# A change to a kernel

A Trainium2 kernel in raw Bass. Each change is traced through the code before it is run; then its result is given, and at the end why.

## The kernel

This version passes the check below. Parts that the changes do not touch are left out, as marked.

~~~python
from contextlib import ExitStack
import concourse.bass as bass
from concourse import mybir
F32, F16, BF16, I32 = mybir.dt.float32, mybir.dt.float16, mybir.dt.bfloat16, mybir.dt.int32
ALU = mybir.AluOpType
ACT = mybir.ActivationFunctionType
AX = mybir.AxisListType
P = 128
B, S, D = 128, 128, 256
H = 16
HD = D // H
F = 1024
G = 4
NG = B // G
T = G * S
KT = D // P
FT = F // P
PAIRS = H // 2
HALF = 64
# ... lines 20 to 23 left out
BLOCKS = S // VW
WS = 8.0
# ... lines 26 to 28 left out
GAMMA_EPS = 1e-6
MASKED = 1e-9
NEG = -1e30
HI, LO = 0, 1
# ... lines 33 to 39 stand in the diff
    def __init__(self, x, ctx, mask, sWq, sbq, sWk, sbk, sWv, sbv, sWo, sbo,
                 xWq, xbq, xWk, xbk, xWv, xbv, xWo, xbo, Wfc, lnw, lnb, Wp):
# ... lines 42 to 45 left out
        self.Wfc, self.lnw, self.lnb, self.Wp = Wfc, lnw, lnb, Wp
# ... lines 47 to 54 stand in the diff
        self.s2B = sb("s2B", [P, D])
        self.c2B = sb("c2B", [P, D])
        self.ident = sb("ident", [P, P])
# ... lines 58 to 69 left out
def allocators(nc, stack, program):
    sb = lambda name, shape, dt=F32: stack.enter_context(nc.sbuf_tensor(name, shape, dt))
    ps = lambda name, shape, dt=F32: stack.enter_context(nc.psum_tensor(name, shape, dt))
    sem = lambda name: program.enter_context(nc.semaphore(name))
    return sb, ps, sem
def wait(engine, sem, count):
    if not isinstance(count, int) or count > 0:
        engine.wait_ge(sem, count)
# ... lines 78 to 100 stand in the diff
            mlp.unrolled(sp, lambda i: mlp.sync(sp, i))
            mlp.await_stores(sp)
# ... lines 103 to 111 stand in the diff
        @block.scalar
        def _(act):
# ... lines 114 to 123 stand in the diff
        @block.vector
        def _(dve):
# ... lines 126 to 170 stand in the diff
        ones = sb("ones", [P, P])
        asum = sb("asum", [P, 2])
        thr = sb("thr", [P, 2])
        nthr = sb("nthr", [P, 2])
        cntW = sb("cntW", [P, 1])
        imask = sb("imask", [P, S], I32)
# ... lines 177 to 208 stand in the diff
                act.dma_start(bcol[:, n], b.rearrange("(m p) -> p m", p=P), allow_slow_non_contiguous=True).then_inc(bias_in, 16)
            for n, b in enumerate(ins.v_biases):
# ... lines 211 to 217 stand in the diff
                nc.gpsimd.memset(t[:, :], 0.0).then_inc(zeroed, 1)
# ... lines 219 to 223 left out
            nc.gpsimd.memset(ones[:, :], 1.0).then_inc(zeroed, 1)
# ... lines 225 to 228 left out
            for r in range(2):
                if r:
                    pool.wait_ge(consts, 3)
                nc.gpsimd.affine_select(out=sh.sel[:, :, :], in_=sh.sel[:, :, :], compare_op=ALU.not_equal, fill=SHIFT,
                                        base=-(HALF * r + STEP - 1), pattern=[[-2 * STEP, FT // 2], [-STEP * FT, KT]],
                                        channel_multiplier=1).then_inc(consts, 1)
        def turn_weights(pe):
            pe.wait_ge(consts, 2)
# ... lines 237 to 243 stand in the diff
                elif n == 7:
                    pe.wait_ge(bv_split, 2)
                pe.wait_ge(w_in[n], 16)
                for mt in range(KT):
                    for kt in range(KT):
# ... lines 249 to 259 stand in the diff
            for n, w in enumerate(ORDER):
                act.wait_ge(w_T, n + 1)
                nc.scalar.activation(WT[:, w, HI], bank[:, TURN[n], :].rearrange("p (k o) -> p k o", k=KT),
                                     ACT.Copy, scale=WS).then_inc(w_hi, 1)
            act.wait_ge(w_lo, 1)
        def mask_parts(dve):
            dve.wait_ge(mask_in, 16)
# ... lines 267 to 272 left out
            for n in range(2):
                half = slice(HALF * n, HALF * (n + 1))
                nc.vector.tensor_copy(maskc2[:, n], maskc[:, half].unsqueeze(1).broadcast_to([P, 2, HALF]))
                nc.vector.tensor_copy(ident2[:, n], ident[:, half].unsqueeze(1).broadcast_to([P, 2, HALF])).then_inc(dup_done, 1)
# ... lines 277 to 280 left out
        def weights_low(dve):
# ... lines 282 to 288 stand in the diff
                    for o in range(2):
# ... lines 290 to 293 left out
                        last.then_inc(order_done, 1)
                if n == 6:
# ... lines 296 to 298 left out
                    last.then_inc(bv_split, 1)
                    dve.wait_ge(bv_split, 1)
                    for c in range(2 * KT):
                        last = nc.vector.tensor_tensor(bvB[:, LO, c], bank[:, TURN[7], c:c + 1].broadcast_to([P, P]), bvB[:, HI, c], ALU.subtract)
                    last.then_inc(bv_split, 1)
                dve.wait_ge(w_hi, n + 1)
# ... lines 305 to 312 stand in the diff
                half = slice(HALF * n, HALF * (n + 1))
                for h in range(2):
                    nc.vector.tensor_copy(pick[half, h, HALF * h:HALF * (h + 1)], ident[half, half])
            dve.wait_ge(cnt_done, 1)
            nc.vector.tensor_scalar(mfloor[:, :], cntW[:, :], 0.0, NEG, ALU.is_le, ALU.mult).then_inc(cnt_done, 1)
            for jq in range(4):
                for block in range(BLOCKS):
                    nc.vector.tensor_scalar(cntL[VW * jq:VW * (jq + 1), block:block + 1], cntW[VW * block:VW * (block + 1), :], WS, None,
# ... lines 321 to 326 stand in the diff
                for h in range(2):
# ... lines 328 to 351 stand in the diff
            nc.tensor.transpose(bank[:, 5, 0:S], maskc[:, :], ident[:, :])
            for n, (rows, cols) in enumerate(((ident2, maskc), (maskc2, ident))):
                for h in range(2):
                    at = (2 * n + h) * S
                    last = nc.tensor.matmul(bank[:, 4, at:at + S], rows[:, h].rearrange("p a c -> p (a c)"), cols[:, :], start=True, stop=True)
# ... lines 357 to 425 stand in the diff
    def __init__(self, cross, g, n):
        self.cross, self.g, self.n, self.k = cross, g, n, n // 2
        self.wq, self.wk, self.wv, self.wo = range(4 if cross else 0, 8 if cross else 4)
# ... lines 429 to 432 left out
        self.src = sb(n + "_src", [P, G, D])
# ... lines 434 to 439 left out
        self.xb = sb(n + "_xb", [P, 2, G, D])
# ... lines 441 to 445 left out
        self.loaded = sem(n + "_loaded")
        self.stats_done = sem(n + "_stats_done")
        self.moments = sem(n + "_moments")
        self.var_ready = sem(n + "_var_ready")
        self.rstd_ready = sem(n + "_rstd_ready")
        self.nmean_ready = sem(n + "_nmean_ready")
        self.nmr_ready = sem(n + "_nmr_ready")
        self.xn_ready = sem(n + "_xn_ready")
        self.xb_ready = sem(n + "_xb_ready")
# ... lines 455 to 459 left out
        self.qk_lo = sem(n + "_qk_lo")
# ... lines 461 to 482 left out
def attention(nc, program, ins, sh, x1_dram, x2_dram, prep):
    x_groups = ins.x.rearrange("(n b) s d -> n s b d", b=G)
# ... lines 485 to 493 left out
    with ExitStack() as stack:
        sb, ps, sem = allocators(nc, stack, program)
# ... lines 496 to 501 stand in the diff
        odd_stk = sb("odd_stk", [P, 2, 2, FT // 2, KT, T], F16)
        even.stk, odd.stk = even_stk, odd_stk
        att = sb("att", [P, KT, T])
# ... lines 505 to 516 stand in the diff
        pbank = ps("product_bank", [P, 2, 512])
# ... lines 518 to 524 left out
        def stored_by(job):
            return stored if job.cross else x1_stored
# ... lines 527 to 532 stand in the diff
        def slots(program, first, last):
            for n in range(first, last):
                program(Slot(n))
        def stacked_by(count):
            return 16 * (STACK_DMAS * count + min(count, 2))
        def stack_rows(sp, ch, job, block):
            ring = job.k % 2
            parts, done, count = ((slice(1, 3), ch.qk_hi, 4), (slice(0, 3, 2), ch.qk_lo, 2), (slice(1, 4, 2), ch.qk_lo, 4))[block]
            sp.wait_ge(done, 4 * job.k + count)
            for j in range(FT // 2):
                rows = slice(2 * HD * j, 2 * HD * (j + 1))
                sp.dma_start(ch.stk[block::STEP, ring, :, j], qk[rows, parts]).then_inc(ch.stacked, 16)
            if block == 0:
# ... lines 546 to 552 stand in the diff
                             transpose=True).then_inc(done, 16)
# ... lines 554 to 569 left out
            def load():
                if s.load:
                    source = (x1_groups if s.load.cross else x_groups)[s.load.g]
                    if s.load.cross:
                        sp.wait_ge(x1_stored, 16 * (s.load.g + 1))
                    wait(sp, a.xb_ready, s.load.k)
                    sp.dma_start(a.src[:, :, :], source).then_inc(a.loaded, 16)
# ... lines 577 to 586 left out
            def maxima():
                if s.max:
                    sp.wait_ge(a.mT_out, s.max.k + 1)
                    sp.dma_start(a.stk[STEP - 1::2 * STEP, s.max.k % 2, 0].rearrange("p j k t -> p (j k) t"),
                                 a.negmT[:, :].unsqueeze(1).broadcast_to([H, FT, T])).then_inc(a.m_in, 16)
            turn_context()
            stacks(0)
            stacks(1)
# ... lines 595 to 603 stand in the diff
                pool.wait_ge(hi_ready, count)
                nc.gpsimd.tensor_tensor(out, src, hi, ALU.subtract).then_inc(lo_ready, 1)
# ... lines 606 to 611 left out
            def low_norm():
                if s.norm:
                    low(xs[:, LO], xn[:, :, :], xs[:, HI], a.xs_hi, a.xs_lo, s.norm.k + 1)
            def residual():
# ... lines 616 to 627 stand in the diff
                    nc.gpsimd.tensor_tensor(a.xb[:, s.norm.k % 2], a.src[:, :, :], bias, ALU.add).then_inc(a.xb_ready, 1)
            def deviations():
                if s.mom:
                    pool.wait_ge(b.moments, s.mom.k + 1)
                    nc.gpsimd.tensor_tensor(b.ve[:, :], b.mv[:, :, 1], sh.eps[:, :], ALU.add).then_inc(b.var_ready, 1)
                    nc.gpsimd.tensor_tensor(b.nmean[:, :], b.mv[:, :, 0], sh.mone[:, :].broadcast_to([P, G]), ALU.mult).then_inc(b.nmean_ready, 1)
                    pool.wait_ge(b.var_ready, s.mom.k + 1)
                    wait(pool, b.xn_ready, s.mom.k)
                    nc.gpsimd.tensor_tensor(b.rstd[:, :], b.ve[:, :], sh.mhalf[:, :], ALU.pow).then_inc(b.rstd_ready, 1)
                    pool.wait_ge(b.nmean_ready, s.mom.k + 1)
                    pool.wait_ge(b.rstd_ready, s.mom.k + 1)
                    nc.gpsimd.tensor_tensor(b.nmr[:, :], b.nmean[:, :], b.rstd[:, :], ALU.mult).then_inc(b.nmr_ready, 1)
            low_context()
# ... lines 641 to 647 stand in the diff
            act = nc.scalar
# ... lines 649 to 652 left out
            def tile(n):
                if s.proj:
# ... lines 655 to 657 left out
                    act.activation(qk[:, 1 + n // 2, n % 2], pbank[:, n % 2], ACT.Identity,
                                   bias=sh.bcol[:, 2 * s.proj.which + n // 2, n % 2:n % 2 + 1]).then_inc(b.qk_hi, 1)
# ... lines 660 to 736 left out
            values_out(1)
# ... lines 738 to 746 stand in the diff
                    g, eight = divmod(m, 2)
                    dve.tensor_reduce(a.mx[:, g * H:(g + 1) * H].rearrange("p (r e j) -> p r e j", r=2, e=2)[:, :, eight],
                                      sbank[:, :, :].rearrange("p r (j k) -> p r j k", j=4), AX.X, ALU.max).then_inc(a.max_done, 1)
            def tile(n):
                if s.proj:
                    dve.wait_ge(b.qk_hi, 4 * s.proj.k + n + 1)
# ... lines 753 to 767 left out
            def outputs(ch, job, qd):
# ... lines 769 to 789 left out
                kt, side = divmod(qd, 2)
                to = att[:, kt].rearrange("p (b t c) -> p b t c", b=G, t=BLOCKS)[:, :, :, HD * side:HD * (side + 1)]
# ... lines 792 to 796 left out
            def negate():
                if s.max:
                    dve.wait_ge(a.max_done, 8 * s.max.k + 8)
                    if s.max.cross:
                        dve.scalar_tensor_tensor(a.negm[:, :], a.mx[:, :], sh.mfloor[:, :], sh.mshift[:, :].broadcast_to([P, G * H]), ALU.max, ALU.mult).then_inc(a.negm_ready, 1)
                    else:
                        dve.tensor_tensor(a.negm[:, :], a.mx[:, :], sh.mshift[:, :].broadcast_to([P, G * H]), ALU.mult).then_inc(a.negm_ready, 1)
            def masked_arguments():
# ... lines 805 to 822 stand in the diff
            else:
                masked_values()
                outputs(a, s.out, 3)
# ... lines 826 to 851 stand in the diff
                for h in range(2):
# ... lines 853 to 906 left out
            def tile(n):
                if s.proj is None:
                    return
                k = s.proj.k
# ... lines 911 to 917 stand in the diff
                    elif s.max:
                        pe.wait_ge(a.qk_lo, 4 * s.max.k + 4)
                else:
                    pe.wait_ge(b.qk_lo, 4 * k + n - 1)
                if n == 2 and s.proj.cross:
                    pe.wait_ge(c_turned, 16 * (s.proj.g + 1))
# ... lines 924 to 991 left out
            tile(3)
# ... lines 993 to 998 stand in the diff
            products(0, 1)
# ... lines 1000 to 1013 left out
            masked_values()
# ... lines 1015 to 1020 stand in the diff
            sp.wait_ge(primed, count)
        def prime_queries(dve, ch, ring, consts):
            dve.wait_ge(consts, 4)
            dve.tensor_copy(ch.stk[:, ring, 1], sh.sel[:, :, :].unsqueeze(3).broadcast_to([P, FT // 2, KT, T])).then_inc(primed, 1)
        def prime_values(dve, ch):
# ... lines 1026 to 1037 stand in the diff
    STEPS = 2 * G
    TURN_BANK = (0, 1, 2, 0, 1, 2, 0, 1)
    with ExitStack() as stack:
        sb, ps, sem = allocators(nc, stack, program)
        src = sb("ffn_src", [P, 2, G, D])
# ... lines 1043 to 1056 left out
        hnmr = sb("hnmr", [P, G])
# ... lines 1058 to 1068 stand in the diff
        xhi_ready, xlo_ready, x_turned = sem("ffn_xhi_ready"), sem("ffn_xlo_ready"), sem("ffn_x_turned")
# ... lines 1070 to 1163 left out
        def dve_body(i):
# ... lines 1165 to 1172 left out
            for half in range(2):
                k = 2 * i + half
                n, q, f = k + 1, k - 1, k - 2
                for s in range(STEPS):
# ... lines 1177 to 1206 left out
                    if s > 3 and here(n + 1):
                        if s == 4:
                            dve.wait_ge(loaded[half], 16 * ((n + 1) // 2 + 1) if isinstance(n, int) else 16 * (i + 2))
                        dve.bn_stats(stats[:, s - 4], src[:, half, s - 4]).then_inc(stats_done, 1)
        def pe_body(i):
            pe = nc.tensor
            def second(q, t):
                pe.wait_ge(glo_ready, 8 * q + t + 1)
                for b in range(G):
# ... lines 1216 to 1222 stand in the diff
            for half in range(2):
                k = 2 * i + half
                n, q, f = k + 1, k - 1, k - 2
                for s in range(STEPS):
                    if here(q):
                        if s == 0:
                            pe.wait_ge(hid_ready, 8 * (q + 1))
                        wait(pe, glo_ready, 8 * q + s - (2 if s > 2 else (5 if s == 2 else 1)))
# ... lines 1231 to 1233 left out
                    if s == 0 and here(f):
                        second(f, FT - 1)
# ... lines 1236 to 1246 stand in the diff
                        for t in ((), (), (0,), (1,), (2,), (3,), (4,), (5, 6))[s]:
                            second(q, t)
        def load_first(sp):
# ... lines 1250 to 1255 stand in the diff
            for i in range(1, NG // 2 + 1):
# ... lines 1257 to 1260 left out
        part = Program()
        part.steps, part.unrolled, part.load_first, part.await_stores = steps, unrolled, load_first, await_stores
        part.sync, part.gpsimd, part.scalar, part.vector, part.tensor = sp_body, pool_body, act_body, dve_body, pe_body
# ... lines 1264 to 1282 left out
~~~

## The check

Each version is built for the chip and then run in the instruction-level simulator with its race detector on. The run must end, and the outputs must be finite and agree with the reference within bounds. A version can fail by a data race, a semaphore race, a deadlock, NaN or inf, wrong values, a read of memory that it has not written, or a refusal by the build. The simulator fills memory that was never written with NaN and refuses most reads of bytes that still belong to an earlier tile.

## Change 1, to the kernel above

~~~diff
--- before.py
+++ after.py
@@ -33,7 +33,8 @@
 SPLITS = ((HI, HI), (LO, HI), (HI, LO))
 SQ, SK, SV, SO, XQ, XK, XV, XO = range(8)
 STACK_DMAS = 3 * FT // 2 + 1
-PREPARED = 29600
+PREPARED = 33775
+PREPARED_LATE = 528
 LEAD = 6
 CTX_RINGS = 3
 class Inputs:
@@ -47,8 +48,6 @@
 class Shared:
     def __init__(self, sb):
         self.WT = sb("WT", [P, 8, 2, KT, D], F16)
-        self.wfcT = sb("wfcT", [P, KT, F], F16)
-        self.wpT = sb("wpT", [P, FT, D], F16)
         self.bcol = sb("bcol", [P, 4, KT])
         self.boB = sb("boB", [P, 2, D])
         self.lnwc = sb("lnwc", [P, FT])
@@ -78,23 +77,32 @@
 def decoder_layer_kernel(nc, ins, out):
     x1_dram = nc.dram_tensor("x1_scratch", (B, S, D), F32, kind="Internal").ap()
     x2_dram = nc.dram_tensor("x2_scratch", (B, S, D), F32, kind="Internal").ap()
+    wfc_dram = nc.dram_tensor("wfc_scratch", (P, KT * F), F16, kind="Internal").ap()
+    wp_dram = nc.dram_tensor("wp_scratch", (P, FT * D), F16, kind="Internal").ap()
     with ExitStack() as stack, nc.Block() as block:
         sb, _, _ = allocators(nc, stack, stack)
         sh = Shared(sb)
-        prep = setup(nc, stack, ins, sh)
+        prep = setup(nc, stack, ins, sh, wfc_dram, wp_dram)
         att = attention(nc, stack, ins, sh, x1_dram, x2_dram, prep)
-        mlp = ffn(nc, stack, sh, x2_dram, out, att)
+        mlp = ffn(nc, stack, sh, x2_dram, out, att, wfc_dram, wp_dram)
         LAST = 2 * NG
         @block.sync
         def _(sp):
             att.load_first(sp)
-            prep.load_weights(sp)
-            att.slots(lambda s: att.sync(sp, s), -3, -1)
+            prep.load_weights(sp, 0, 2)
+            att.slots(lambda s: att.sync(sp, s), -3, -2)
+            prep.load_weights(sp, 2, 8)
+            att.slots(lambda s: att.sync(sp, s, loads=False), -2, -1)
+            prep.load_ffn(sp)
             att.await_primed(sp, 1)
-            att.slots(lambda s: att.sync(sp, s), -1, 0)
+            att.slots(lambda s: att.sync(sp, s, loads=False), -1, 0)
+            att.load_second(sp)
             att.await_primed(sp, 8)
+            att.slots(lambda s: att.sync(sp, s, prep.turn_made), 0, 1)
+            att.slots(lambda s: att.sync(sp, s), 1, 2)
+            prep.store_made(sp)
             att.load_context(sp)
-            att.slots(lambda s: att.sync(sp, s), 0, LAST)
+            att.slots(lambda s: att.sync(sp, s), 2, LAST)
             mlp.load_first(sp)
             mlp.sync(sp, -1)
             att.slots(lambda s: att.sync(sp, s), LAST, LAST + 2)
@@ -103,9 +111,8 @@
         @block.gpsimd
         def _(pool):
             prep.constants(pool)
-            att.slots(lambda s: att.gpsimd(pool, s), -3, -2)
-            att.slots(lambda s: att.gpsimd(pool, s, prep.bo_done), -2, -1)
-            att.slots(lambda s: att.gpsimd(pool, s), -1, LAST)
+            att.slots(lambda s: att.gpsimd(pool, s, prep.bo_done), -3, 0)
+            att.slots(lambda s: att.gpsimd(pool, s), 0, LAST)
             mlp.gpsimd(-1)
             att.slots(lambda s: att.gpsimd(pool, s), LAST, LAST + 2)
             mlp.steps(pool, mlp.gpsimd)
@@ -114,10 +121,11 @@
             prep.load_small(act)
             att.slots(att.scalar, -3, -1)
             prep.weights_high(act)
+            att.slots(att.scalar, -1, 0)
             prep.magnitudes(act)
-            att.slots(att.scalar, -1, 0)
+            att.slots(att.scalar, 0, 1)
             prep.projection_out(act)
-            att.slots(att.scalar, 0, LAST)
+            att.slots(att.scalar, 1, LAST)
             mlp.scalar(-1)
             att.slots(att.scalar, LAST, LAST + 2)
             mlp.steps(act, mlp.scalar)
@@ -126,45 +134,45 @@
             att.prime_queries(dve, att.even, 0, prep.consts)
             att.slots(att.vector, -3, -2)
             prep.mask_parts(dve)
+            att.prime_queries(dve, att.odd, 0, prep.consts)
             att.slots(att.vector, -2, -1)
             prep.weights_low(dve)
-            prep.ternary(dve)
-            att.slots(att.vector, -1, 0)
+            att.slots(lambda s: att.vector(s, late=True), -1, 0)
+            prep.bias_out(dve)
+            prep.mask_out(dve)
+            att.prime_values(dve, att.even)
+            att.prime_queries(dve, att.even, 1, prep.consts)
+            att.prime_values(dve, att.odd)
+            att.prime_queries(dve, att.odd, 1, prep.consts)
+            att.slots(lambda s: att.vector(s, prep.ternary, first=True), 0, 1)
+            att.slots(lambda s: att.vector(s, prep.tables_out), 1, 2)
             prep.mask_tables(dve)
-            prep.tables(dve)
-            prep.ternary_out(dve)
-            prep.tables_out(dve)
-            att.prime_values(dve, att.even)
-            att.prime_queries(dve, att.odd, 0, prep.consts)
-            att.prime_queries(dve, att.even, 1, prep.consts)
-            att.prime_queries(dve, att.odd, 1, prep.consts)
-            att.prime_values(dve, att.odd)
-            att.slots(att.vector, 0, LAST)
+            att.slots(att.vector, 2, LAST)
             mlp.vector(-1)
             att.slots(att.vector, LAST, LAST + 2)
             mlp.steps(dve, mlp.vector)
         @block.tensor
         def _(pe):
             prep.turn_weights(pe)
+            att.slots(att.tensor, -3, 0)
+            prep.bias_products(pe)
+            prep.mask_products(pe)
             prep.total(pe)
-            att.slots(att.tensor, -3, 0)
-            prep.mask_products(pe)
-            prep.turn_ternary(pe, att.even.qk_lo)
-            prep.table_products(pe)
-            prep.await_tables(pe)
-            att.slots(att.tensor, 0, LAST + 2)
+            att.slots(att.tensor, 0, 1)
+            prep.await_masks(pe)
+            att.slots(lambda s: att.tensor(s, prep.table_products), 1, 2)
+            att.slots(att.tensor, 2, LAST + 2)
             mlp.steps(pe, mlp.tensor)
 class Program:
     pass
-def setup(nc, program, ins, sh):
-    WT, wfcT, wpT, bcol, boB, c2B, s2B = sh.WT, sh.wfcT, sh.wpT, sh.bcol, sh.boB, sh.c2B, sh.s2B
+def setup(nc, program, ins, sh, wfc_dram, wp_dram):
+    WT, bcol, boB, c2B, s2B = sh.WT, sh.bcol, sh.boB, sh.c2B, sh.s2B
     ident, ident16, pick, mhalf = sh.ident, sh.ident16, sh.pick, sh.mhalf
     maskB, maskBT, maskcT, cntL, mfloor = sh.maskB, sh.maskBT, sh.maskcT, sh.cntL, sh.mfloor
     with ExitStack() as stack:
         sb, ps, sem = allocators(nc, stack, program)
         held = sb("held_for_attention", [P, PREPARED])
         fnat = sb("fnat", [P, 2, F * KT])
-        neg = sb("neg", [P, F * KT])
         lnb_col = sb("lnb_col", [P, FT])
         bv_col = sb("bv_col", [P, 2 * KT])
         bvB = sb("bvB", [P, 2, 2 * KT, P], F16)
@@ -177,32 +185,48 @@
         maskc = sb("maskc", [P, S])
         maskc2 = sb("maskc2", [P, 2, 2, HALF])
         ident2 = sb("ident2", [P, 2, 2, HALF])
+        identO = sb("identO", [P, P])
+        held_late = sb("held_for_outputs", [P, PREPARED_LATE])
         wnat = sb("wnat", [P, 8, KT, D])
-        wout = sb("wout", [P, 2, KT, D])
-        wpT32 = wnat[:, 0:4].rearrange("p w k d -> p (w k) d")
+        wpT = sb("wpT_made", [P, FT, D], F16)
+        neg = sb("neg", [P, F * KT])
+        tern = wnat[:, 0:4].rearrange("p w k d -> p (w k d)").bitcast(F16).rearrange("p (n e) -> p n e", n=2)
         lnB = wnat[:, 4:6].rearrange("p w k (a c) -> p (w k a) c", c=P)
-        identO = sb("identO", [P, P])
+        wfcT = wnat[:, 6:8].rearrange("p w k d -> p (w k d)").bitcast(F16)
+        wout = neg[:, 0:2 * KT * D].rearrange("p (n k d) -> p n k d", n=2, k=KT)
+        wpT32 = neg[:, :].rearrange("p (t d) -> p t d", t=FT)
         bank = ps("setup_bank", [P, 8, 512])
         w_in = [sem("w_in%d" % n) for n in range(8)]
-        f_in, bias_in, lnb_in, lnw_in, mask_in = sem("f_in"), sem("bias_in"), sem("lnb_in"), sem("lnw_in"), sem("mask_in")
+        f_in, bias_in, mask_in = sem("f_in"), sem("bias_in"), sem("mask_in")
         zeroed, consts = sem("zeroed"), sem("consts")
         w_T, w_hi, w_lo = sem("w_T"), sem("w_hi"), sem("w_lo")
-        abs_done, total_done, gamma_done, thr_done = sem("abs_done"), sem("total_done"), sem("gamma_done"), sem("thr_done")
+        abs_done, total_done, thr_done = sem("abs_done"), sem("total_done"), sem("thr_done")
         neg_done, tern_done = sem("neg_done"), sem("tern_done")
-        fc_T, fc_out, pj_T, pj_out = sem("fc_T"), sem("fc_out"), sem("pj_T"), sem("pj_out")
+        made_turned, pj_out = sem("made_turned"), sem("pj_out")
         lnb_done, c2_mm, c2_done = sem("lnb_done"), sem("c2_mm"), sem("c2_done")
         dup_done, m_mm, m_out = sem("dup_done"), sem("m_mm"), sem("m_out")
         m_done, cnt_done = sem("m_done"), sem("cnt_done")
-        bv_turned, order_done, bv_split, bo_mm, bo_done = sem("bv_turned"), sem("order_done"), sem("bv_split"), sem("bo_mm"), sem("bo_done")
+        made_stored, bv_turned, order_done, bv_split, bo_mm, bo_done = sem("made_stored"), sem("bv_turned"), sem("order_done"), sem("bv_split"), sem("bo_mm"), sem("bo_done")
         ORDER = (SQ, SK, SV, XQ, XK, XV, SO, XO)
         TURN = (6, 7, 0, 1, 2, 3, 4, 5)
-        PROJECTION = (6, 0)
-        def load_weights(sp):
-            for n, w in enumerate(ORDER):
+        def load_weights(sp, first, last):
+            for n in range(first, last):
+                w = ORDER[n]
                 sp.dma_start(wnat[:, w], ins.weights[w].rearrange("(m p) i -> p m i", p=P)).then_inc(w_in[n], 16)
+        def load_ffn(sp):
             sp.dma_start(fnat[:, 0], ins.Wfc.rearrange("(t p) d -> p t d", p=P)).then_inc(f_in, 16)
             sp.dma_start(fnat[:, 1], ins.Wp.rearrange("(t p) h -> p t h", p=P)).then_inc(f_in, 16)
-            sp.dma_start(lnb_col[:, :], ins.lnb.rearrange("(t p) -> p t", p=P), allow_slow_non_contiguous=True).then_inc(lnb_in, 16)
+            sp.dma_start(lnb_col[:, :], ins.lnb.rearrange("(t p) -> p t", p=P), allow_slow_non_contiguous=True).then_inc(f_in, 16)
+        def turn_made(sp):
+            sp.wait_ge(tern_done, 1)
+            sp.dma_start(wfcT.rearrange("p (a s) -> p a s", s=P), tern[:, 0], transpose=True).then_inc(made_turned, 16)
+            sp.wait_ge(tern_done, 2)
+            sp.dma_start(wpT[:, :, :].rearrange("p t (m s) -> p (t m) s", s=P), tern[:, 1], transpose=True).then_inc(made_turned, 16)
+        def store_made(sp):
+            sp.wait_ge(made_turned, 32)
+            sp.dma_start(wfc_dram, wfcT).then_inc(made_stored, 16)
+            sp.dma_start(wp_dram, wpT[:, :, :].rearrange("p t d -> p (t d)")).then_inc(made_stored, 16)
+            sp.wait_ge(made_stored, 32)
         def load_small(act):
             act.dma_start(imask[:, :], ins.mask[0, 0]).then_inc(mask_in, 16)
             for n, b in enumerate(ins.qk_biases):
@@ -211,7 +235,7 @@
                 act.dma_start(bv_col[:, n * KT:(n + 1) * KT], b.rearrange("(m p) -> p m", p=P), allow_slow_non_contiguous=True).then_inc(bias_in, 16)
             for n in range(2):
                 act.dma_start(boB[:, n], ins.o_biases[n].partition_broadcast(P)).then_inc(bias_in, 16)
-            act.dma_start(sh.lnwc[:, :], ins.lnw.rearrange("(t p) -> p t", p=P), allow_slow_non_contiguous=True).then_inc(lnw_in, 16)
+            act.dma_start(sh.lnwc[:, :], ins.lnw.rearrange("(t p) -> p t", p=P), allow_slow_non_contiguous=True).then_inc(bias_in, 16)
         def constants(pool):
             nc.gpsimd.memset(sh.sel[:, :, :], 0.0).then_inc(zeroed, 1)
             for t in (ident, ident16):
@@ -237,7 +261,7 @@
             for n, w in enumerate(ORDER):
                 if n == 4:
                     pe.wait_ge(order_done, 1)
-                    pe.wait_ge(bias_in, 16 * 8)
+                    pe.wait_ge(bias_in, 16 * 9)
                     nc.tensor.matmul(bank[:, TURN[7], 0:2 * KT], identO[:, :], bv_col[:, :], start=True, stop=True).then_inc(bv_turned, 1)
                 elif n == 6:
                     pe.wait_ge(order_done, 3)
@@ -249,11 +273,12 @@
                         features = wout[:, n - 6, mt, kt * P:(kt + 1) * P] if n > 5 else wnat[:, w, mt, kt * P:(kt + 1) * P]
                         last = nc.tensor.transpose(bank[:, TURN[n], kt * D + mt * P:kt * D + (mt + 1) * P], features, ident[:, :])
                 last.then_inc(w_T, 1)
+        def bias_products(pe):
             pe.wait_ge(w_lo, 8)
             for n, wo in enumerate((SO, XO)):
                 for m, (a, wp) in enumerate(SPLITS):
                     for kt in range(KT):
-                        last = nc.tensor.matmul(bank[:, 0, n * D:(n + 1) * D], bvB[:, a, n * KT + kt], WT[:, wo, wp, kt],
+                        last = nc.tensor.matmul(bank[:, 3, n * D:(n + 1) * D], bvB[:, a, n * KT + kt], WT[:, wo, wp, kt],
                                                 start=(m == 0 and kt == 0), stop=(m == 2 and kt == KT - 1))
             last.then_inc(bo_mm, 1)
         def weights_high(act):
@@ -282,7 +307,7 @@
             for side in range(2):
                 last = nc.vector.tensor_copy(by_quads(identO[:, :], side), by_heads(ident[:, :], side))
             last.then_inc(order_done, 1)
-            dve.wait_ge(bias_in, 16 * 8)
+            dve.wait_ge(bias_in, 16 * 9)
             nc.vector.tensor_scalar(bcol[:, :, :], bcol[:, :, :], WS, None, ALU.mult)
             for n, w in enumerate(ORDER):
                 if n == 4:
@@ -305,8 +330,9 @@
                 nc.vector.scalar_tensor_tensor(WT[:, w, LO].rearrange("p k o -> p (k o)"), bank[:, TURN[n], :], WS,
                                                WT[:, w, HI].rearrange("p k o -> p (k o)"),
                                                ALU.mult, ALU.subtract).then_inc(w_lo, 1)
+        def bias_out(dve):
             dve.wait_ge(bo_mm, 1)
-            nc.vector.scalar_tensor_tensor(boB[:, :, :].rearrange("p n d -> p (n d)"), bank[:, 0, :], 1.0 / WS,
+            nc.vector.scalar_tensor_tensor(boB[:, :, :].rearrange("p n d -> p (n d)"), bank[:, 3, :], 1.0 / WS,
                                            boB[:, :, :].rearrange("p n d -> p (n d)"), ALU.mult, ALU.add).then_inc(bo_done, 1)
         def mask_tables(dve):
             for n in range(2):
@@ -321,6 +347,7 @@
                                             ALU.mult).then_inc(cnt_done, 1)
             dve.wait_ge(cnt_done, 2)
             nc.vector.tensor_scalar(mfloor[:, :], mfloor[:, :], MASKED * HD ** 0.5 * SHIFT, None, ALU.add).then_inc(cnt_done, 1)
+        def mask_out(dve):
             dve.wait_ge(m_mm, 1)
             nc.vector.tensor_copy(maskcT[:, :], bank[:, 5, 0:S])
             for n, to in enumerate((maskB, maskBT)):
@@ -328,24 +355,30 @@
                     at = (2 * n + h) * S
                     last = nc.vector.tensor_scalar(to[:, h], bank[:, 4, at:at + S], NEG, None, ALU.mult)
             last.then_inc(m_out, 1)
-        def ternary(dve):
-            dve.wait_ge(total_done, 1)
-            nc.vector.tensor_scalar(thr[:, :], bank[:, 0, 0:2], 1.0 / (F * D), GAMMA_EPS, ALU.mult, ALU.add).then_inc(gamma_done, 1)
-            dve.wait_ge(gamma_done, 1)
-            nc.vector.tensor_scalar(nthr[:, :], thr[:, :], -0.5, None, ALU.mult).then_inc(thr_done, 1)
-            dve.wait_ge(thr_done, 1)
-            nc.vector.tensor_scalar(thr[:, :], thr[:, :], 0.5, None, ALU.mult).then_inc(thr_done, 1)
-            dve.wait_ge(thr_done, 2)
-            for n in range(2):
+        def ternary(dve, m):
+            by_t, by_k = "p (t k c) -> p k t c", "p (k t c) -> p k t c"
+            if m == 1:
+                dve.wait_ge(total_done, 1)
+                nc.vector.tensor_scalar(thr[:, :], bank[:, 2, 0:2], 1.0 / (F * D), GAMMA_EPS, ALU.mult, ALU.add).then_inc(thr_done, 1)
+                dve.wait_ge(thr_done, 1)
+                nc.vector.tensor_scalar(nthr[:, :], thr[:, :], -0.5, None, ALU.mult).then_inc(thr_done, 1)
+                dve.wait_ge(thr_done, 2)
+                nc.vector.tensor_scalar(thr[:, :], thr[:, :], 0.5, None, ALU.mult).then_inc(thr_done, 1)
+                dve.wait_ge(thr_done, 3)
+            if m in (1, 3):
+                n = m // 2
                 wait(dve, tern_done, n)
                 nc.vector.tensor_scalar(neg[:, :], fnat[:, n], nthr[:, n:n + 1], None, ALU.is_lt).then_inc(neg_done, 1)
+            if m in (2, 4):
+                n = m // 2 - 1
+                natural, turned = ((by_t, by_k), (by_k, by_t))[n]
+                to, src, low = tern[:, n].rearrange(turned, k=KT, t=FT), fnat[:, n].rearrange(natural, k=KT, t=FT), neg[:, :].rearrange(natural, k=KT, t=FT)
                 dve.wait_ge(neg_done, n + 1)
-                nc.vector.scalar_tensor_tensor(fnat[:, n], fnat[:, n], thr[:, n:n + 1], neg[:, :],
-                                               ALU.is_gt, ALU.subtract).then_inc(tern_done, 1)
-        def ternary_out(dve):
-            for kt in range(KT):
-                dve.wait_ge(fc_T, kt + 1)
-                nc.vector.tensor_copy(wfcT[:, kt].rearrange("p (a h) -> p a h", a=2), bank[:, 2 * kt:2 * kt + 2, :]).then_inc(fc_out, 1)
+                for k in range(KT):
+                    last = nc.vector.scalar_tensor_tensor(to[:, k], src[:, k], thr[:, n:n + 1], low[:, k], ALU.is_gt, ALU.subtract)
+                last.then_inc(tern_done, 1)
+            if m == 6:
+                tables(dve)
         def mask_products(pe):
             pe.wait_ge(w_lo, 8)
             pe.wait_ge(dup_done, 2)
@@ -357,69 +390,47 @@
             last.then_inc(m_mm, 1)
         def total(pe):
             pe.wait_ge(abs_done, 2)
-            pe.wait_ge(bo_done, 1)
-            nc.tensor.matmul(bank[:, 0, 0:2], ones[:, :], asum[:, :], start=True, stop=True).then_inc(total_done, 1)
-        def turn_ternary(pe, tiles_out):
-            fc = fnat[:, 0].rearrange("p (t d) -> p t d", t=FT)
-            pj = fnat[:, 1].rearrange("p (t h) -> p t h", t=KT)
-            pe.wait_ge(tern_done, 2)
-            for kt in range(KT):
-                for t in range(FT):
-                    last = nc.tensor.transpose(bank[:, 2 * kt + t // 4, (t % 4) * P:(t % 4 + 1) * P],
-                                               fc[:, t, kt * P:(kt + 1) * P], ident[:, :])
-                last.then_inc(fc_T, 1)
-            for half in range(2):
-                if half:
-                    pe.wait_ge(fc_out, 1)
-                else:
-                    pe.wait_ge(tiles_out, 4)
-                for t in range(4 * half, 4 * half + 4):
-                    for m in range(KT):
-                        o = (t % 2) * D + m * P
-                        last = nc.tensor.transpose(bank[:, PROJECTION[half] + t // 2 % 2, o:o + P], pj[:, m, t * P:(t + 1) * P], ident[:, :])
-                last.then_inc(pj_T, 1)
+            nc.tensor.matmul(bank[:, 2, 0:2], ones[:, :], asum[:, :], start=True, stop=True).then_inc(total_done, 1)
         def magnitudes(act):
-            act.wait_ge(f_in, 32)
+            act.wait_ge(f_in, 48)
             for n in range(2):
                 wait(act, abs_done, n)
                 nc.scalar.activation(neg[:, :], fnat[:, n], ACT.Abs, accum_out=asum[:, n:n + 1]).then_inc(abs_done, 1)
         def projection_out(act):
-            for to in (wpT32, wpT):
-                for half in range(2):
-                    act.wait_ge(pj_T, half + 1)
-                    nc.scalar.activation(to[:, 4 * half:4 * half + 4, :].rearrange("p (a t) d -> p a (t d)", a=2),
-                                         bank[:, PROJECTION[half]:PROJECTION[half] + 2, :], ACT.Copy).then_inc(pj_out, 1)
+            act.wait_ge(made_turned, 32)
+            act.wait_ge(tern_done, 2)
+            nc.scalar.activation(wpT32[:, :, :], wpT[:, :, :], ACT.Copy).then_inc(pj_out, 1)
         def tables(dve):
-            dve.wait_ge(lnb_in, 16)
-            dve.wait_ge(lnw_in, 16)
+            dve.wait_ge(f_in, 48)
+            dve.wait_ge(bias_in, 16 * 9)
             for t in range(FT):
                 nc.vector.tensor_copy(lnB[:, t, 0:HALF], lnb_col[:, t:t + 1].broadcast_to([P, HALF]))
                 last = nc.vector.tensor_copy(lnB[:, t, HALF:P], sh.lnwc[:, t:t + 1].broadcast_to([P, HALF]))
             last.then_inc(lnb_done, 1)
-        def tables_out(dve):
+        def tables_out(dve, m):
+            if m != 2:
+                return
             dve.wait_ge(c2_mm, 1)
             for n, to in enumerate((c2B, s2B)):
                 for half in range(2):
-                    last = nc.vector.tensor_copy(to[HALF * half:HALF * (half + 1), :], bank[HALF * n:HALF * (n + 1), 2, 0:D])
+                    last = nc.vector.tensor_copy(to[HALF * half:HALF * (half + 1), :], bank[HALF * n:HALF * (n + 1), 5, 0:D])
             last.then_inc(c2_done, 1)
+            dve.wait_ge(c2_done, 1)
         def table_products(pe):
             pe.wait_ge(lnb_done, 1)
-            pe.wait_ge(fc_out, 2)
+            pe.wait_ge(pj_out, 1)
             for t in range(FT):
-                if t % 4 == 0:
-                    pe.wait_ge(pj_out, t // 4 + 1)
-                last = nc.tensor.matmul(bank[:, 2, 0:D], lnB[:, t], wpT32[:, t], start=(t == 0), stop=(t == FT - 1))
+                last = nc.tensor.matmul(bank[:, 5, 0:D], lnB[:, t], wpT32[:, t], start=(t == 0), stop=(t == FT - 1))
             last.then_inc(c2_mm, 1)
-        def await_tables(pe):
+        def await_masks(pe):
             pe.wait_ge(m_out, 1)
-            pe.wait_ge(pj_out, 4)
-            pe.wait_ge(c2_done, 1)
         prep = Program()
-        prep.load_weights, prep.load_small, prep.constants = load_weights, load_small, constants
+        prep.load_weights, prep.load_ffn, prep.load_small, prep.constants = load_weights, load_ffn, load_small, constants
+        prep.turn_made, prep.store_made = turn_made, store_made
         prep.turn_weights, prep.weights_high, prep.weights_low, prep.mask_parts = turn_weights, weights_high, weights_low, mask_parts
-        prep.mask_products, prep.turn_ternary, prep.ternary, prep.ternary_out = mask_products, turn_ternary, ternary, ternary_out
+        prep.bias_products, prep.bias_out, prep.mask_products, prep.mask_out = bias_products, bias_out, mask_products, mask_out
         prep.magnitudes, prep.projection_out, prep.mask_tables, prep.total = magnitudes, projection_out, mask_tables, total
-        prep.table_products, prep.tables, prep.tables_out, prep.await_tables = table_products, tables, tables_out, await_tables
+        prep.ternary, prep.table_products, prep.tables_out, prep.await_masks = ternary, table_products, tables_out, await_masks
         prep.consts, prep.w_lo, prep.bo_done = consts, w_lo, bo_done
         return prep
 class Job:
@@ -496,6 +507,7 @@
         even_stk = sb("even_stk", [P, 2, 2, FT // 2, KT, T], F16)
         even = Chain("even", sb, sem)
         odd = Chain("odd", sb, sem)
+        held = sb("held_wait", [P, 1])
         xn = sb("xn", [P, G, D])
         xs = sb("xs", [P, 2, G, D], F16)
         qk = sb("qk", [P, 4, KT, T], F16)
@@ -505,12 +517,11 @@
         attT = sb("attT", [P, KT, T])
         ahl = sb("ahl", [P, 2, KT, T], F16)
         prob = sb("prob", [P, 3, 2, T])
-        cin = sb("ctx_in", [P, G, D])
-        chl = sb("ctx_hl", [P, CTX_RINGS, 2, G, KT, S], F16)
         rec = sb("rec", [P, QUADS, G * BLOCKS])
         ew = sb("ew", [P, BLOCKS, G, QUADS])
         ue = sb("ue", [P, BLOCKS, G, QUADS, HD + 1])
-        held = sb("held_wait", [P, 1])
+        cin = sb("ctx_in", [P, G, D])
+        chl = sb("ctx_hl", [P, CTX_RINGS, 2, G, KT, S], F16)
         sbank = ps("score_bank", [P, 2, 512])
         ebank = ps("exp_bank", [P, 2, 512])
         obank = ps("out_bank", [P, 2, 512])
@@ -527,6 +538,7 @@
         class Slot:
             def __init__(self, n):
                 job = lambda i: jobs[i] if 0 <= i < len(jobs) else None
+                self.n = n
                 self.a, self.b = (odd, even) if n % 2 else (even, odd)
                 self.past, self.out, self.exp, self.max = job(n - 3), job(n - 2), job(n - 1), job(n)
                 self.proj, self.norm, self.mom, self.load = job(n + 1), job(n + 2), job(n + 3), job(n + 4)
@@ -546,7 +558,7 @@
                 blank = ch.stk[2 * STEP - 1::2 * STEP, ring, 1, 0, 0:1].broadcast_to([H, FT, T])
                 for first in (STEP - 1, 2 * STEP - 1)[:2 if job.k < 2 else 1]:
                     sp.dma_start(ch.stk[first::2 * STEP, ring, 0].rearrange("p j k t -> p (j k) t"), blank).then_inc(ch.stacked, 16)
-        def sp_slot(sp, s):
+        def sp_slot(sp, s, extra=None, loads=True):
             a, b = s.a, s.b
             def turn(to, done):
                 sp.dma_start(to.rearrange("p a b k s -> p (a b k) s"), xs[:, :, :, :].rearrange("p a b d -> p (a b d)"),
@@ -595,9 +607,12 @@
             load_next_context()
             turn_input()
             stacks(2)
+            if extra:
+                extra(sp)
             maxima()
             store()
-            load()
+            if loads:
+                load()
         def pool_slot(pool, s, bias_done=None):
             a, b = s.a, s.b
             def low(out, src, hi, hi_ready, lo_ready, count):
@@ -616,12 +631,15 @@
                 if s.out:
                     pool.wait_ge(a.op_out, s.out.k + 1)
                     nc.gpsimd.tensor_tensor(xn[:, :, :], xn[:, :, :], a.xb[:, s.out.k % 2], ALU.add).then_inc(a.y_ready, 1)
+            def biased_first():
+                pool.wait_ge(bias_done, 1)
+                for ch in (b, a):
+                    bias = sh.boB[:, 0:1, :].broadcast_to([P, G, D])
+                    nc.gpsimd.tensor_tensor(ch.xb[:, 0], ch.src[:, :, :], bias, ALU.add).then_inc(ch.xb_ready, 1)
             def biased():
                 if s.norm:
                     if s.out:
                         pool.wait_ge(a.y_ready, s.out.k + 1)
-                    if bias_done is not None:
-                        pool.wait_ge(bias_done, 1)
                     if s.max:
                         pool.wait_ge(a.negm_ready, s.max.k + 1)
                     bias = sh.boB[:, s.norm.which:s.norm.which + 1, :].broadcast_to([P, G, D])
@@ -641,7 +659,10 @@
             low_outputs(a, s.out, 1)
             low_norm()
             residual()
-            biased()
+            if bias_done is None:
+                biased()
+            elif s.proj:
+                biased_first()
             low_outputs(b, s.exp, 0)
             deviations()
         def act_slot(s):
@@ -738,9 +759,10 @@
             maxima_in()
             split_outputs(b, s.exp, 0)
             masked_weights()
-        def dve_slot(s):
+        def dve_slot(s, between=None, late=False, first=False):
             dve = nc.vector
             a, b = s.a, s.b
+            before = Slot(s.n - 1)
             def maximum(m):
                 if s.max:
                     dve.wait_ge(a.s_mm, 8 * s.max.k + m + 1)
@@ -805,18 +827,21 @@
                 if s.max and s.max.cross:
                     dve.wait_ge(m_turned, s.max.g + 1)
                     dve.tensor_scalar(ew[:, :, :, :].rearrange("p t b q -> p (t b q)"), sbank[:, 1, 0:BLOCKS * G * QUADS], 0.0, MASKED * HD ** 0.5, ALU.min, ALU.add).then_inc(earg_ready, 1)
-            def moments():
-                if s.mom:
-                    dve.wait_ge(b.loaded, 16 * (s.mom.k + 1))
+            def moments(b, job):
+                if job:
+                    dve.wait_ge(b.loaded, 16 * (job.k + 1))
                     for g in range(G):
                         dve.bn_stats(b.stats[:, g], b.src[:, g]).then_inc(b.stats_done, 1)
-                    dve.wait_ge(b.stats_done, 4 * s.mom.k + 4)
+                    dve.wait_ge(b.stats_done, 4 * job.k + 4)
                     dve.memset(held[:, :], 0.0)
-                    wait(dve, b.var_ready, s.mom.k)
-                    wait(dve, b.nmean_ready, s.mom.k)
+                    wait(dve, b.var_ready, job.k)
+                    wait(dve, b.nmean_ready, job.k)
                     for g in range(G):
                         last = dve.bn_aggr(b.mv[:, g], b.stats[:, g])
                     last.then_inc(b.moments, 1)
+            def more(m):
+                if between:
+                    between(dve, m)
             if s.out and s.out.cross and s.exp and s.exp.cross:
                 outputs(a, s.out, 3)
                 masked_values()
@@ -826,26 +851,34 @@
             tile(0)
             turn_att(a, s.out, 1)
             maximum(0)
+            if first:
+                moments(a, before.mom)
             tile(1)
             maximum(1)
+            more(1)
             maximum(2)
+            more(2)
             tile(2)
             tile(3)
             maximum(3)
+            more(3)
             outputs(b, s.exp, 0)
             maximum(4)
+            more(4)
             maximum(5)
             outputs(b, s.exp, 1)
             turn_att(b, s.exp, 0)
             maximum(6)
+            more(6)
             outputs(b, s.exp, 2)
             maximum(7)
             negate()
-            moments()
+            if not late:
+                moments(b, s.mom)
             masked_arguments()
         def den_jobs(job):
             return sum(1 for other in crosses if other.n < job.n and other.n % 2 == job.n % 2)
-        def pe_slot(s):
+        def pe_slot(s, extra=None):
             pe = nc.tensor
             a, b = s.a, s.b
             def add_mask(bank, mask):
@@ -911,7 +944,7 @@
                 if n == 0:
                     pe.wait_ge(b.x_turned, 16 * (k + 1))
                     if s.proj.n == 0:
-                        pe.wait_ge(prep.w_lo, 8)
+                        pe.wait_ge(prep.w_lo, 2)
                 if n < 2:
                     if s.exp:
                         pe.wait_ge(b.v_ready, 2 * s.exp.k + n + 1)
@@ -993,6 +1026,8 @@
             shifted(1)
             scores(2)
             shifted(2)
+            if extra:
+                extra(pe)
             weighted(0)
             scores(3)
             shifted(3)
@@ -1015,6 +1050,10 @@
             weighted(3)
         def load_first(sp):
             sp.dma_start(even.src[:, :, :], x_groups[0]).then_inc(even.loaded, 16)
+        def load_second(sp):
+            for ch, g in ((even, 2), (odd, 3)):
+                sp.wait_ge(ch.xb_ready, 1)
+                sp.dma_start(ch.src[:, :, :], x_groups[g]).then_inc(ch.loaded, 16)
         def load_context(sp):
             sp.dma_start(cin[:, :, :], ctx_groups[0]).then_inc(c_loaded, 16)
         def await_primed(sp, count):
@@ -1026,12 +1065,12 @@
             dve.memset(ch.vals[:, G * H * VC:], 0.0).then_inc(primed, 1)
             dve.memset(ch.vals[:, 0:G * H * VC].rearrange("p (a c) -> p a c", c=VC)[:, :, HD:VC], WS).then_inc(primed, 1)
         part = Program()
-        part.slots, part.load_first, part.load_context, part.await_primed = slots, load_first, load_context, await_primed
+        part.load_second, part.slots, part.load_first, part.load_context, part.await_primed = load_second, slots, load_first, load_context, await_primed
         part.prime_queries, part.prime_values, part.even, part.odd = prime_queries, prime_values, even, odd
         part.sync, part.gpsimd, part.scalar, part.vector, part.tensor = sp_slot, pool_slot, act_slot, dve_slot, pe_slot
         part.stored = stored
         return part
-def ffn(nc, program, sh, x2_dram, out, before):
+def ffn(nc, program, sh, x2_dram, out, before, wfc_dram, wp_dram):
     x2_groups = x2_dram.rearrange("(n b) s d -> n s b d", b=G)
     out_groups = out.rearrange("(n b) s d -> n s b d", b=G)
     HF = F // 2
@@ -1058,11 +1097,14 @@
         ghl = sb("ghl", [P, 2, FT, T], F16)
         y = sb("ffn_y", [P, 2, G, D])
         held = sb("ffn_held_wait", [P, 2, G + 1])
+        wfcT = sb("wfcT", [P, KT, F], F16)
+        wpT = sb("wpT", [P, FT, D], F16)
         hbk = ps("hbk", [P, 2, HF])
         tbk = ps("tbk", [P, 3, T])
         ybk = ps("ybk", [P, G, D])
         loaded = [sem("ffn_even_loaded"), sem("ffn_odd_loaded")]
         stored = [sem("ffn_even_stored"), sem("ffn_odd_stored")]
+        made_loaded = sem("made_loaded")
         stats_done = sem("ffn_stats_done")
         moments, var_ready, rstd_ready = sem("ffn_moments"), sem("ffn_var_ready"), sem("ffn_rstd_ready")
         nmr_ready, xn_ready, xc_ready = sem("ffn_nmr_ready"), sem("ffn_xn_ready"), sem("ffn_xc_ready")
@@ -1216,7 +1258,7 @@
                     if t == 0 and b % 2 == 0:
                         wait(pe, y_ready, 4 * (q - 1) + b + 2)
                     for part in (HI, LO):
-                        last = pe.matmul(ybk[:, b], ghl[:, part, t, b * S:(b + 1) * S], sh.wpT[:, t],
+                        last = pe.matmul(ybk[:, b], ghl[:, part, t, b * S:(b + 1) * S], wpT[:, t],
                                          start=(t == 0 and part == HI and b % 2 == 0), stop=(t == FT - 1 and part == LO),
                                          skip_group_check=True)
                 last.then_inc(y_mm, 1)
@@ -1236,11 +1278,13 @@
                     if here(k):
                         if s == 0:
                             pe.wait_ge(x_turned, 16 * (k + 1))
+                            if isinstance(k, int) and k == 0:
+                                pe.wait_ge(made_loaded, 32)
                         wait(pe, hid_ready, 8 * k + s - 1)
                         for part in (HI, LO):
                             for kt in range(KT):
                                 last = pe.matmul(hbk[:, s % 2], xhl[:, half, part, s // 2, kt],
-                                                 sh.wfcT[:, kt, s % 2 * HF:(s % 2 + 1) * HF],
+                                                 wfcT[:, kt, s % 2 * HF:(s % 2 + 1) * HF],
                                                  start=(part == HI and kt == 0), stop=(part == LO and kt == KT - 1))
                         last.then_inc(h_mm, 1)
                     if here(q):
@@ -1250,6 +1294,8 @@
             sp.wait_ge(before.stored, 16 * (NG - 2))
             for n in range(2):
                 sp.dma_start(src[:, n], x2_groups[n]).then_inc(loaded[n], 16)
+            sp.dma_start(wfcT[:, :, :].rearrange("p k f -> p (k f)"), wfc_dram).then_inc(made_loaded, 16)
+            sp.dma_start(wpT[:, :, :].rearrange("p t d -> p (t d)"), wp_dram).then_inc(made_loaded, 16)
         def unrolled(sp, body):
             body(0)
             sp.wait_ge(before.stored, 16 * NG)
~~~

### Trace

1. Hunks in order.
- Constants: `PREPARED` 29600 to 33775, new `PREPARED_LATE = 528`.
- `Shared` loses `wfcT` and `wpT`. Two DRAM scratches are added.
- SP: loads are split, `load_ffn`, `load_second`, `turn_made` in slot 0, `store_made` before `load_context`.
- Pool: `bo_done` covers slots -3 to -1. ACT: `magnitudes` follows slot -1, `projection_out` follows slot 0.
- DVE: four primes come before slot 0; `ternary` runs inside slot 0, `tables_out` inside slot 1, `mask_tables` after slot 1.
- PE: `bias_products`, `mask_products`, `total`; `table_products` inside slot 1.
- Setup buffers: `identO` and `held_late` stand before `wnat`; `tern`, `lnB`, `wfcT` view `wnat`; `wout`, `wpT32` view `neg`. PSUM setup banks 2, 3 and 5 get new uses.
- DMA transposes replace PE turning.
- Attention: `held` moves up; `cin` and `chl` move behind `ue`. Slots gain hooks, and the `w_lo` wait drops from 8 to 2.
- FFN holds `wfcT` and `wpT` itself and waits `made_loaded`.

2. Early loads. Slots -2 and -1 run with `loads=False`, so jobs 2 and 3 are loaded by `load_second`, which waits `xb_ready` 1 on each chain. Who raises it? `biased_first` runs only where `s.proj` exists: slot -1, job 0. It raises both chains once. Slot 0 then loads job 4 (k=2), needing `xb_ready` 2 on even, which `biased` raises in Pool slot 0. The counts meet.

3. Moments. DVE slot -1 has `late=True`; slot 0 calls `moments(a, before.mom)`, job 2 on even. Pool slot -1 waits for it in `deviations`, its last step. Can DVE slot 0 reach it? Only `maximum(0)` stands before it, besides `tile(0)`; it needs the stacks of job 0, whose `qk_lo` comes from slot -1, and Pool has already passed `low_norm`. No cycle is visible.

4. Bias path. `bias_products` waits `w_lo` 8, writes bank 3, raises `bo_mm`; `bias_out` reads bank 3 and raises `bo_done`. PE reaches it after slots -3 to -1; none of those visibly waits for Pool's biased rows. It closes at `dve.wait_ge(bo_mm, 1)`.

5. Ternary. `thr_done` takes 1, 2, 3, with waits 1, 2, 3. m=1 writes `neg` from fnat 0, m=2 writes `tern[:,0]`; m=3 waits `tern_done` 1 before rewriting `neg`; m=4 raises 2. `magnitudes` writes `neg` too, ordered by `abs_done` through `total_done`. `wout` in `neg` was read by PE before `w_T` 8, and `w_hi` carries that to ACT.

6. DMA transposes. `turn_made` issues 2-byte transposes from SP into SBUF. The Trainium skill's DMA page restricts the plain transpose to HWDGE and warns about two streams; these go on SP like the `turn` ones, so one stream. Each source is [128, 2048]. For part 0, `to[:, k]` has order (k t c), so block (k t) turned gives `wfcT` with k outer. For part 1 the order becomes (t k c), giving `wpT` with t outer. Both fit.

7. PSUM. If the setup bank and attention's banks start together, bank 5 is `obank[:, 1]`. `table_products` writes it in PE slot 1 before `weighted(0)`; DVE reads it after `maximum(2)` and holds on `c2_done`. The next write to that bank is DVE's own transpose in `outputs`, behind that hold. The transpose is in left-out lines, and nothing printed contradicts this.

8. Overlay of SBUF. Setup and attention each open their own `ExitStack` inside the same outer one, so attention's tensors start where `held_for_attention` starts. Sizes behind `held` in setup: fnat 16384, lnb_col 32, bv_col 16, bvB 2048, ones 512, asum/thr/nthr 24. So `cntW` stands about 19016 bytes past 135100, near byte 154116. Then cntW 4, imask 512, maskc 512, maskc2 1024, ident2 1024, identO 512: held_late starts near 157704 and ends near 159816.

9. Where do attention's tensors lie? Let E be the end of `odd_stk`. All four primes now run before `ternary`, so `odd_stk` must end near or below 135100, else priming writes live fnat. Behind E: att, attT, ahl at 4096 each, prob 12288, rec 256. With E close under 135100, prob spans about 147270 to 159560 and rec ends near 159816, exactly the end of `held_for_outputs`. That match fits the name. The chain sizes are left out, so E is inferred, not proven.

10. In that layout att, attT, ahl and the start of prob lie on fnat. Slot 1 writes them. ACT waits `tern_done` 2 in `projection_out` before slot 1, so fnat is dead by then. `lnb_col` is read at m=6 of slot 0, before `negate` of that slot, on which job 0's exponentials depend. These close.

11. Of the other small setup buffers under prob, thr and nthr are done in slot 0 and ones, asum ahead of it; maskc, maskc2, ident2 by `m_mm`, ahead of slot 0. What about `cntW`? `mask_tables` reads it in `nc.vector.tensor_scalar(mfloor[:, :], cntW[:, :], ...)` and in the cntL loop, and it now runs after DVE slot 1. Its only wait is `dve.wait_ge(cnt_done, 1)`, met long before. In slot 1 `s.exp` is job 0, so its probabilities go to `prob` during that slot. Offset 154116 falls in prob's second ring part (about 151370 to 155460).

12. Is the read ordered against those writes? DVE slot 1 handles `outputs(b, s.exp, 0..2)`, then `negate` and moments. The fourth quad is taken only as `outputs(a, s.out, 3)` of slot 2. With 8 pairs over 3 ring parts, part 1 would hold pairs 1, 4 and 7, and pair 7 belongs to that last quad. DVE need not have waited for its exponential when it reads `cntW`. Nothing makes ACT in slot 1 wait for `mask_tables`. The earlier writes of part 1 have already replaced the counts too.

13. If E were lower by about 12 KiB, `cin` would cover byte 154116 instead. Ahead of `att.load_context(sp)` SP waits for `made_turned` and `made_stored`, whose producers lie in slot 0, and for nothing that follows `mask_tables`, so the DMA would again be unordered with `mask_tables`. A layout placing `cntW` under ew, ue or the later chl parts would spare it.

14. FFN weights. `store_made` waits 32 before SP goes on, and `load_first` is later on SP; PE waits `made_loaded` 32 at k=0. DRAM is ordered. Whether the new FFN tensors fall on free attention bytes rests on left-out sizes.

15. Weighing. The orders of steps 2 to 7 close. The remaining fault is `cntW`, whose read moved behind slots 0 and 1 while its bytes lie outside both held regions and, by the fitted layout, under `prob`. The detector should meet the unordered pair ACT write and DVE read before any output is compared; wrong counts would follow otherwise. The forecast is a data race, with doubt because the chain sizes are left out.

Verdict before the run: it fails with a data race (chance of passing: 33 in 100).

### Result

The version read memory that it had not written, or went out of bounds.

~~~text
RuntimeError: Attempt to read data for sbuf tensor cntW (id: 34) accessed memory that's potentially conflicting with
  - prob (line 70, 
~~~

## Trying a fix

Steps 11 and 12 found this: the refused read is of `cntW` (id 34), over `prob` (line 70, where the message is cut), after slot 1. `mask_tables` must read before slot 0; ahead of `mask_out`, `m_out` covers its tables and no buffer moves.

~~~diff
--- before.py
+++ after.py
@@ -140,4 +140,5 @@
             att.slots(lambda s: att.vector(s, late=True), -1, 0)
             prep.bias_out(dve)
+            prep.mask_tables(dve)
             prep.mask_out(dve)
             att.prime_values(dve, att.even)
@@ -147,5 +148,4 @@
             att.slots(lambda s: att.vector(s, prep.ternary, first=True), 0, 1)
             att.slots(lambda s: att.vector(s, prep.tables_out), 1, 2)
-            prep.mask_tables(dve)
             att.slots(att.vector, 2, LAST)
             mlp.vector(-1)
~~~

The counts are consumed before `negate` of slot 0, so before any exponential can fill `prob`. `mask_parts` still comes first, no count changes, and PE's wait for `m_out` now also follows the writes of `pick` and `cntL`. Space is unchanged. The remaining risk is a second overlay fault that this one hid, under `prob`, `rec`, `ue` or the FFN tensors, whose placement rests partly on left-out sizes. Chance of passing: 82 in 100.

The patched version passed the check.

The run confirms that the counts were read too late: the same `cntW`, in the same bytes, passes once `mask_tables` precedes slot 0. No run on a chip was made. The patch cures the fault and gives up one part of the change, `mask_tables` behind slot 1. Another place to mend would be `cntW` itself, held in `Shared` if space allows (not run). Putting it ahead of `mask_out`, rather than elsewhere before slot 0, was not tested alone. The try's "must read before slot 0" is stricter than needed: a read inside slot 0 ahead of `negate`, where `tables` reads `lnb_col`, should also precede the exponentials (not run). That the exponentials wait for `negate` rests on left-out lines.

## Why change 1 failed

The deciding rule is the check's: it refuses most reads, through the old tensor, of bytes taken over by another. In the first kernel `prep.mask_tables(dve)` stood before `att.slots(att.vector, 0, LAST)`, and that order protected the read. A chip would be harmed: the shared bytes likely hold exponentials by then, so `mfloor` and `cntL` would be computed from them (not run).

The trace in hindsight. The cause was reached in steps 11 and 12, but the class chosen in step 15 was wrong. Step 12 built the verdict on the last quad, whose write might still be pending, and gave one closing sentence to what decides the case: the earlier writes of that part "have already replaced the counts too".

By the trace's own count, pairs 1 and 4 also use that ring part. DVE slot 1 calls `outputs(b, s.exp, 0)` to `outputs(b, s.exp, 2)` before `mask_tables` starts, so those writes likely come first; their waits are in left-out lines. A stale read on that order ranks above a race that is only possible, and the check refuses such a read outright. Step 15 assumed that the detector would speak first.

Step 11 says "Its only wait is `dve.wait_ge(cnt_done, 1)`", but `mask_tables` also has `dve.wait_ge(cnt_done, 2)`; that wait does not order it against ACT. Step 5 names the wrong semaphore: ACT raises `w_hi` itself, and its own wait on `w_T` in `weights_high` orders its later write of `neg` after the reads of `wout`. Step 13's alternative with `cin` is ruled out by the tensor that the message names. That step also places the producers of `made_stored` in slot 0, but SP issues those stores in `store_made`, after its slot 1. Step 14's open FFN sizes led to no failure in the patched version.

To carry over. When a change delays the read of a setup tensor whose bytes a later phase reuses, add up its offset against the held regions and find the first write of the new owner. If that write is already ordered before the read, expect a refused stale read rather than a race, unless a later write of the new owner that is not ordered with the read runs first.
